# A change to a kernel

A Trainium2 kernel in raw Bass. Each change is traced through the code before it is run; then its result is given, and at the end why.

## The inputs

From the reference program:

~~~python
kernel_name = 'mk_gnn_preln_d4_gnn_r8_d6eeb2'
~~~

The reference program's inputs, by name, type and shape:

~~~text
x: float32 [1250, 512]
src: int32 [21250]
dst: int32 [21250]
edge_attr_128: float32 [21250, 128]
edge_weight: float32 [21250]
edge_weight1: float32 [21250, 1]
L0_gnn_W_self: float32 [512, 512]
L0_gnn_W_neigh: float32 [512, 512]
L0_gnn_bias: float32 [512]
L0_gnn_gamma: float32 [512]
L0_gnn_beta: float32 [512]
L1_gnn_W1: float32 [512, 256]
L1_gnn_b1: float32 [256]
L1_gnn_W2: float32 [256, 512]
L1_gnn_b2: float32 [512]
L2_gnn_W1: float32 [512, 640]
L2_gnn_b1: float32 [512]
L2_gnn_W2: float32 [512, 512]
L2_gnn_b2: float32 [512]
L2_gnn_W_ih: float32 [1536, 512]
L2_gnn_W_hh: float32 [1536, 512]
L2_gnn_b_ih: float32 [1536]
L2_gnn_b_hh: float32 [1536]
L2_gnn_gamma: float32 [512]
L2_gnn_beta: float32 [512]
L2_gnn_run_mean: float32 [512]
L2_gnn_run_var: float32 [512]
L3_gnn_W: float32 [512, 512]
L3_gnn_b: float32 [512]
~~~

## The kernel

This version passes the check below. Parts that the changes do not touch are left out, as marked.

~~~python
from contextlib import ExitStack
import numpy as np
import concourse.bass as bass
from concourse import mybir
F32 = mybir.dt.float32
I32 = mybir.dt.int32
F32R = mybir.dt.float32r
BF16 = mybir.dt.bfloat16
ALU = mybir.AluOpType
ACT = mybir.ActivationFunctionType
AX_X = mybir.AxisListType.X
P = 128
N = 1250
E = 21250
D = 512
DH = 256
DE = 128
NT = -(-N // P)
KT = D // P
# ... lines 20 to 25 left out
CELLS = NT * NT
# ... lines 27 to 30 left out
AW = CELLS * P
SPARE = 2
SPAN = 512 // (CELLS + 1)
SPANS = -(-J // SPAN)
# ... lines 35 to 39 left out
GROUP = 8
# ... lines 41 to 49 left out
def build_gnn(nc, x_in, src_in, dst_in, attr_in, w_in, w1_in, w_self, w_neigh, b0, gamma0, beta0,
# ... lines 51 to 64 left out
    ys_dram = nc.dram_tensor("ys", (P, NT * D), F32, kind="Internal").ap()
    adj3_dram = nc.dram_tensor("adj3", (P, AW), F32, kind="Internal").ap()
    w1e_dram = nc.dram_tensor("wt_w1e", (P, D), F32, kind="Internal").ap()
    with ExitStack() as ctx:
        def sb(name, shape, dt=F32):
            return ctx.enter_context(nc.sbuf_tensor(name, shape, dt))
        def sem(name):
            return ctx.enter_context(nc.semaphore(name))
        def sb_under(name, shape, dt):
            with nc.sbuf_tensor(name, shape, dt) as tensor:
                return tensor
        low = sb_under("low", [P, 4 * D + 4 * P], F32R)
        hot_dst = low[:, 4 * D:].rearrange("p (c f) -> p c f", c=4)
        low_part = low[:, 0:4 * D].rearrange("p (c f) -> p c f", c=4)
        parts3 = sb_under("parts3", [P, 2 * NT * D + 4 * NT * P], F32R)
        h3 = parts3[:, 0:2 * NT * D].rearrange("p (a s f) -> p a s f", a=2, s=NT)
        a3 = parts3[:, 2 * NT * D:].rearrange("p (b a s d) -> p b a s d", b=2, a=2, s=NT)
        def sb_behind(words, name, shape, dt):
            with nc.sbuf_tensor(name + "_before", [P, words], F32):
# ... lines 84 to 89 stand in the diff
        matrices = arena[:, 0:3 * AW].rearrange("p (m f) -> p m f", m=3)
        nodes = arena[:, 2 * AW:].rearrange("p (a t d) -> p a t d", a=3, t=NT)
        xs = nodes[:, 0]
        h = nodes[:, 1]
        g = arena[:, 2 * AW + 2 * NT * D:]
        ws_high = sb_under("ws_high", [P, 2, KT, D], F32R)
        ws = sb("ws", [P, 2, KT, D])
        high = sb_under("high", [P, 4, D], F32R)
        tiles = sb("tiles", [P, 4, D])
        vec = sb("vec", [P, 3, D])
        free = sb("free", [P, 2 * D + 2 * P])
        cellm = free[:, 0:CELL_CHUNKS * 4].rearrange("p (c w) -> p c w", c=CELL_CHUNKS)
        pay1 = sb("pay1", [P, J, 4])
        idx1 = sb("idx1", [P, J], I32)
        idx2 = sb("idx2", [P, J], I32)
        pay2 = sb("pay2", [P, J, 2])
        ident = sb("ident", [P, P])
        iota1 = sb("iota1", [P, P])
        ones = sb("ones", [P, 1])
# ... lines 109 to 146 left out
        assert scur[0] <= 2 * AW
# ... lines 148 to 167 left out
        before = temp(B1)
# ... lines 169 to 178 left out
        assert GROUP * P + GROUP // 2 * 3 * P <= arena.shape[1] - 3 * AW
        spare = arena[:, 3 * AW:]
# ... lines 181 to 195 left out
        hT = tiles[:, 0:2].rearrange("p b (k n) -> p b k n", k=KT)
# ... lines 197 to 201 left out
        w1_sb = ws[:, 1].rearrange("p k f -> p (k f)")[:, 0:KT * DH].rearrange("p (k f) -> p k f", k=KT)
        w2_sb = ws[:, 1].rearrange("p k f -> p (k f)")[:, KT * DH:KT * DH + 2 * D].rearrange("p (k f) -> p k f", k=2)
        r2 = g.rearrange("p (t f) -> p t f", t=NT)
        gru_w = adj[:, low.shape[1]:low.shape[1] + 6 * KT * D].rearrange("p (b k f) -> p b k f", b=6, k=KT)
        gru_end = low.shape[1] + 6 * KT * D
        acur = [gru_end]
        def adj_part(words):
            a = adj[:, acur[0]:acur[0] + words]
            acur[0] += words
            return a
        rows = adj_part(GROUP * D).rearrange("p (c f) -> p c f", c=GROUP)
        erow = adj_part(GROUP * EW).rearrange("p (c f) -> p c f", c=GROUP)
        erow_far = ws[:, 1].rearrange("p k f -> p (k f)")[:, 0:GROUP * EW].rearrange("p (c f) -> p c f", c=GROUP)
        erowT = adj_part(4 * P).rearrange("p (c f) -> p c f", c=4)
        w1e_sb = adj_part(D)
        def edge_rows(k, n=1):
            bank = erow if k % WIDE < GROUP else erow_far
            return bank[:, k % GROUP:k % GROUP + n]
        def lows(k):
# ... lines 221 to 227 stand in the diff
        assert acur[0] <= 2 * CELLS * P
        at3 = gru_end + 6 * D
        assert at3 >= parts3.shape[1] and at3 + 2 * NT * P <= vec2_start
        adj_part3 = adj[:, at3:at3 + 2 * NT * P].rearrange("p (b s d) -> p b s d", b=2, s=NT)
        b1_v, bx_v, by_v, bz_v, bw_v, cr_v, cz_v, cn_v = (vec2[:, k] for k in range(8))
        sc_v, sh_v = free[:, 0:D], free[:, D:2 * D]
        ering_high = sb_under("ering_high", [P, 2, D], F32R)
        ering = sb("ering", [P, COL, EW])
        assert over_rows + 9 * D <= vec2_start and low.shape[1] == (KT + 1) * D
        gru_high = [[ws_high[:, 0, k] for k in range(KT)],
                    [spare_high[:, 2 + k] for k in range(KT)],
                    [spare_high[:, n] for n in (0, 1, 6, 7)],
                    [ws_high[:, 1, k] for k in range(KT)],
                    [low[:, k * D:(k + 1) * D] for k in range(KT)],
                    [low[:, KT * D:(KT + 1) * D], spare_high[:, 8], ering_high[:, 0], ering_high[:, 1]]]
        loaded = sem("loaded")
        ends_loaded = sem("ends_loaded")
        edges_loaded = sem("edges_loaded")
# ... lines 246 to 265 left out
        for_act, act_read = sem("for_act"), sem("act_read")
        for_dve, dve_read = sem("for_dve"), sem("dve_read")
# ... lines 268 to 284 left out
        he_ready = sem("he_ready")
        he_stored = [sem(f"he_stored{k}") for k in range(4)]
        ye_stored = [sem(f"ye_stored{k}") for k in range(2)]
        z_loaded = [sem(f"z_loaded{k}") for k in range(2)]
        norm_ready = sem("norm_ready")
        ys_loaded = [sem(f"ys_loaded{k}") for k in range(2)]
        y_used = sem("y_used")
        high3, low3 = sem("high3"), sem("low3")
        p_loaded, w3_loaded = sem("p_loaded"), sem("w3_loaded")
        h_ready = sem("h_ready")
        w_loaded = sem("w_loaded")
        p_stored = [sem(f"p_stored{k}") for k in range(2)]
        g_ready = sem("g_ready")
        rows_passed = sem("rows_passed")
        g_landed = [sem(f"g_landed{k}") for k in range(GROUP)]
        erow_landed = [sem(f"erow_landed{k}") for k in range(WIDE // 4)]
        turned, turned_read = sem("turned"), sem("turned_read")
        hot_distance = sem("hot_distance")
        edge_mm, msg_added, high_ready, msg_ready = sem("edge_mm"), sem("msg_added"), sem("high_ready"), sem("msg_ready")
# ... lines 304 to 309 stand in the diff
        vec2_loaded = sem("vec2_loaded")
        gate_in, gate_out = sem("gate_in"), sem("gate_out")
        x_done = sem("x_done")
        stored = sem("stored")
        blocks = [("w1h", 0), ("hh0", 0), ("hh1", 1), ("hh2", 2), ("w3", 0), ("ih0", 0), ("ih1", 1), ("ih2", 2),
                  ("neigh", 0), ("self", 0)]
        PREFIX2_AFTER = 5
        DINV_AFTER = 5
        act_jobs = []
        for n, (name, third) in enumerate(blocks):
            act_jobs += [("w", n, k) for k in range(5 if n == 0 else KT)]
            if name[0:2] == "ih":
                act_jobs += [("m", third, k) for k in range(KT)] + [("c", third)]
        for t in range(NT + 1):
            act_jobs += ([("hsT", t)] if t < NT else []) + ([("zs", t - 1)] if t else [])
        act_jobs += ["deg0", "deg1"]
        h1_jobs = [("h1T", 0)]
        for t in range(NT):
            h1_jobs += ([("h1T", t + 1)] if t + 1 < NT else []) + [("g1", t)]
        act_jobs += h1_jobs + [("a1T", t) for t in range(NT)]
        act_jobs += [("h2T", t) for t in range(NT)]
        act_jobs += [("agg3T", t) for t in range(NT)]
        A = numbered(act_jobs)
# ... lines 333 to 340 left out
        dve_jobs += [("p2", t) for t in range(NT)]
        for t in range(NT):
            dve_jobs += [("hn", t), ("r", t), ("z", t), ("in", t)]
        dve_jobs += sums_then("agg3", "y3")
# ... lines 345 to 351 left out
        wj = {b: A[("w", b, KT - 1 if b else 4)] + 1 for b in range(len(blocks))}
        raw_src = {"w1h": w1_2, "ih0": w_ih, "ih1": w_ih, "ih2": w_ih, "hh0": w_hh, "hh1": w_hh,
                   "hh2": w_hh, "w3": w_3, "self": w_self, "neigh": w_neigh}
        def act_bank(job):
            return pb[A[job] % 4]
# ... lines 357 to 363 left out
        def store_weights(sp, n):
            sp.wait_ge(act_read, wj[n])
            if n == 0:
                sp.dma_start(w1e_dram, tiles[:, 0]).then_inc(wt_stored[0], 16)
            sp.dma_start(wt_dram[blocks[n][0]], ws[:, n % 2].rearrange("p k f -> p (k f)")).then_inc(wt_stored[n % 2], 16)
        @block.sync
        def _(sp):
# ... lines 371 to 388 left out
            for n, (name, third) in enumerate(blocks):
# ... lines 390 to 409 left out
                if blocks[n - 2][0][0:2] == "ih":
                    gate = blocks[n - 2][1]
                    sp.wait_ge(act_read, A[("c", gate)] + 1)
                    sp.dma_start(wt_dram[f"m{gate}"], m_out.rearrange("p k f -> p (k f)")).then_inc(m_stored, 16)
                    sp.dma_start(c_dram[gate], c_out).then_inc(m_stored, 16)
            for t in range(1, NT + 2):
                if t <= NT:
                    sp.wait_ge(act_read, A[("zs", t - 1)] + 1)
# ... lines 418 to 430 left out
            sp.wait_ge(for_dve, V[("ys", NT - 1)] + 1)
            for k in range(4):
                sp.wait_ge(he_stored[k], 16 * ((NT + 3 - k) // 4))
            sp.dma_start(ws[:].rearrange("p b k f -> p (b k f)"), z_dram[:, 0:2 * KT * D]).then_inc(z_loaded[0], 16)
# ... lines 435 to 449 left out
            edges3 = [0, NT * D, (NT + 2 * KT) * D, 2 * NT * D, AW]
# ... lines 451 to 473 left out
            sp.wait_ge(for_dve, V[("a1", NT - 1)] + 1)
# ... lines 475 to 481 left out
            sp.wait_ge(h_ready, 2 * NT)
# ... lines 483 to 496 left out
            for t in range(NT):
# ... lines 498 to 501 left out
                sp.wait_ge(dve_read, V[("p2", t)] + 1)
# ... lines 503 to 518 left out
            sp.wait_ge(for_dve, V[("hn", NT - 1)] + 1)
# ... lines 520 to 524 left out
            sp.dma_start(ws[:, 0].rearrange("p k f -> p (k f)"), wt_dram["w3"]).then_inc(w3_loaded, 16)
# ... lines 526 to 534 left out
        def _(pool):
# ... lines 536 to 642 left out
            pool.wait_ge(h_ready, 2 * NT)
# ... lines 644 to 653 left out
            def gather_quarter(i, q, prepare_next):
                pool.wait_ge(g_ready, WIDE // 4 * i + q + 1)
                passed()
                for k in range(4 * q, 4 * q + 4):
# ... lines 658 to 663 left out
                    nc.gpsimd.indirect_dma_start(rows[:, k, :], None, p_rows[:, :],
# ... lines 665 to 678 left out
        def _(act):
            def copy_job(job, dst, src=None):
                act.wait_ge(for_act, A[job] + 1)
                b = act_bank(job)
                nc.scalar.copy(dst, b[:, 0:src] if src else b[:]).then_inc(act_read, 1)
# ... lines 684 to 687 left out
            nc.scalar.copy(pay1[:, :, 2], wt_t)
            nc.scalar.copy(pay1[:, :, 3], w1t_t).then_inc(weights_copied, 1)
            for n in range(len(blocks)):
# ... lines 691 to 693 left out
                elif m >= 0:
                    act.wait_ge(for_act, A[("c", blocks[m][1])] + 1)
# ... lines 696 to 698 left out
                for k in range(KT):
                    copy_job(("w", n, k), ws[:, n % 2, k])
                if n == 0:
                    copy_job(("w", 0, 4), tiles[:, 0])
                if blocks[n][0][0:2] == "ih":
# ... lines 704 to 706 left out
                    for k in range(KT):
                        copy_job(("m", gate, k), m_out[:, k])
                    copy_job(("c", gate), c_out)
            def flat(t4):
                return t4.rearrange("p k n -> p (k n)")
            def one_hot_sources():
                def turn(i):
                    for q in range(TURN // 2):
                        at_least(act, block_done, TURN * i + 2 * q - 6)
                        for k in (2 * q, 2 * q + 1):
                            ins = nc.scalar.activation(ohs[:, k], iota1[:], ACT.Abs,
                                                       bias=cellm[:, bass.ds(TURN * i + k, 1), 0:1].rearrange("p a w -> p (a w)"))
                        ins.then_inc(src_distance, 1)
# ... lines 720 to 726 left out
            for t in range(NT):
                if t >= 2:
                    act.wait_ge(for_dve, V[("ys", t - 2)] + 1)
                copy_job(("hsT", t), flat(hT[:, t % 2]))
                if t + 2 < NT:
                    root(("he", t + 2), one_rstd[:])
                if t:
                    copy_job(("zs", t - 1), he[:, (t - 1) % 4])
            copy_job(("zs", NT - 1), he[:, (NT - 1) % 4])
# ... lines 736 to 738 left out
            copy_job("deg0", deg[:, 0:NT], NT)
# ... lines 740 to 743 left out
            for t in range(NT):
                if t == DINV_AFTER:
                    copy_job("deg1", deg[:, NT:2 * NT], NT)
# ... lines 747 to 754 left out
                if t == 2 * KT - 1:
                    act.wait_ge(for_dve, V[("y0", NT - 1)] + 1)
# ... lines 757 to 759 left out
                    nc.scalar.dma_start(ws[:, 0].rearrange("p k f -> p (k f)"), wt_dram["w1h"]).then_inc(p_loaded, 16)
                nc.scalar.activation(h[:, t], xs[:, t], ACT.Relu, bias=mv[:, t, 0:1], scale=rstd[:, t:t + 1]).then_inc(h_ready, 1)
                if t == DINV_AFTER:
                    root("dinv", dinv[:])
            for n, (kind, t) in enumerate(h1_jobs):
                if n == len(h1_jobs) - 2:
                    act.wait_ge(h_ready, NT)
                    nc.scalar.dma_start(vec[:, 0, 0:DH], b1_1.rearrange("(a f) -> a f", a=1).to_broadcast([P, DH])
                                        ).then_inc(vec_loaded, 16)
                    nc.scalar.dma_start(vec[:, 1], b2_1.rearrange("(a f) -> a f", a=1).to_broadcast([P, D])
                                        ).then_inc(vec_loaded, 16)
                if kind == "g1":
                    act.wait_ge(for_act, A[("g1", t)] + 1)
                    nc.scalar.activation(g1[:, t], act_bank(("g1", t))[:, 0:DH], ACT.Copy,
                                         scale=dinv[:, t:t + 1]).then_inc(act_read, 1)
                else:
                    if t >= 2:
                        act.wait_ge(for_act, A[("g1", t - 2)] + 1)
                    copy_job(("h1T", t), flat(hT[:, t % 2]))
            def turned1(t):
# ... lines 780 to 785 stand in the diff
                    turned1(t + 1)
                if t < NT - 1:
                    root(("n1", t), one_rstd[:])
                    root(("h2", t), one_rstd[:])
            act.wait_ge(for_dve, V[("a1", NT - 1)] + 1)
# ... lines 791 to 797 stand in the diff
                    root(("h2", NT - 1), one_rstd[:])
            def turned_copy(c, k):
                act.wait_ge(turned, c + 1)
                at_least(act, edge_mm, c - 3)
                nc.scalar.copy(erowT[:, k % 4], pb[k % 2][:, 0:P]).then_inc(turned_read, 1)
            def relu(c, k):
                act.wait_ge(msg_added, c + 1)
                at_least(act, summed, c - 3)
                row = rows[:, k % GROUP]
                nc.scalar.activation(row if k % 4 == WHOLE else high[:, k % 4], row, ACT.Relu).then_inc(high_ready, 1)
            def hot(c, k):
                act.wait_ge(turned, c + 1)
                nc.scalar.activation(hot_far[:, k % 2], iota1[:], ACT.Abs, bias=edge_rows(k)[:, 0, DE + 1:DE + 2]).then_inc(hot_distance, 1)
                at_least(act, summed, c - 3)
                act.wait_ge(hot_distance, c + 1)
                nc.scalar.activation(hot_dst[:, k % 4], hot_far[:, k % 2], ACT.Relu, bias=1.0, scale=-1.0).then_inc(hot_ready, 1)
            for c in range(4):
                turned_copy(c, c)
            hot(0, 0)
            relu(0, 0)
            def turn(i, n, last):
                for k in range(n):
# ... lines 820 to 829 left out
            def high_of_turned(kind, t):
                if t:
                    act.wait_ge(for_dve, V[("hn" if kind == "hgT" else "in", t - 1)] + 1)
                act.wait_ge(part_turned, 2 * t + (1 if kind == "hgT" else 2))
                nc.scalar.copy(high[:, 0 if kind == "hgT" else 2], part_bank(kind, t)[:]).then_inc(part_high, 1)
            def high_of_weights(b):
                for k in range(KT):
                    nc.scalar.copy(gru_high[b][k], gru_w[:, b, k]).then_inc(weight_high, 1)
            def high_matrix(t):
                act.wait_ge(adj3_loaded[t % 2], 16 * (t // 2 + 1))
                if t >= 2:
                    act.wait_ge(for_dve, V[("agg3", t - 2)] + 1)
                nc.scalar.copy(a3[:, t % 2, 0], adj_part3[:, t % 2]).then_inc(high3, 1)
            def high_rows(k):
                act.wait_ge(h_ready, 2 * NT + k + 1)
                nc.scalar.copy(h3[:, 0, k], h[:, k]).then_inc(high3, 1)
# ... lines 846 to 853 left out
            for t in range(NT):
                if t + 1 < NT:
                    high_of_turned("hgT", t + 1)
                for k in range(2):
                    act.wait_ge(gate_in, 3 * t + k + 1)
                    nc.scalar.activation(gates[:, k], gates[:, k], ACT.Sigmoid).then_inc(gate_out, 1)
                if t + 1 < NT:
                    high_of_turned("r2T", t + 1)
                if t == NT - 1:
                    act.wait_ge(for_dve, V[("in", t)] + 1)
                    high_matrix(0)
                act.wait_ge(gate_in, 3 * t + 3)
                nc.scalar.activation(gates[:, 2], gates[:, 2], ACT.Tanh).then_inc(gate_out, 1)
                if t == NT - 1:
                    for k in range(KT):
                        high_rows(k)
                root(("h3", t), one_rstd[:])
            for k in range(KT, NT):
                high_rows(k)
            high_matrix(1)
            high_matrix(2)
# ... lines 875 to 881 stand in the diff
                    high_matrix(t + 3)
                turned3(t + 1)
        @block.tensor
        def _(pe):
            def to_act(job):
                at_least(pe, act_read, A[job] - 3)
                return act_bank(job)
            def to_dve(job):
                at_least(pe, dve_read, V[job] - 3)
                return dve_bank(job)
            def turn_tile(job, tile):
                b = to_act(job)
                k = tile.shape[-1] // P
                for q in range(k):
                    ins = nc.tensor.transpose(b[:, q * P:(q + 1) * P], tile[:, q * P:(q + 1) * P], ident[:])
                ins.then_inc(for_act, 1)
            def sort_products(job, cols):
                b = to_dve(job)
                nc.tensor.matmul(b[:, 0:cols], tri, ptot[:, 0:cols], start=True, stop=True)
                nc.tensor.matmul(b[:, 128:128 + cols], onesq, ptot[:, 0:cols], start=True, stop=True).then_inc(for_dve, 1)
            def linear(job, parts, wide):
                b, done = (to_dve(job), for_dve) if job in V else (to_act(job), for_act)
                n = sum(x.shape[1] for x, _ in parts)
                m = 0
                for x, w in parts:
                    for k in range(x.shape[1]):
                        ins = nc.tensor.matmul(b[:, 0:wide], x[:, k], w[:, k], start=m == 0, stop=m == n - 1)
                        m += 1
                ins.then_inc(done, 1)
            def turn_weights(n):
                pe.wait_ge(raw_loaded[n % 2], 16 * (n // 2 + 1))
                for k in range(5 if n == 0 else KT):
                    b = to_act(("w", n, k))
                    f = (k * P) % 640
                    for o in range(KT):
                        ins = nc.tensor.transpose(b[:, o * P:(o + 1) * P], wst[:, n % 2, o, f:f + P], ident[:])
                    ins.then_inc(for_act, 1)
# ... lines 919 to 922 left out
            def count_span(g):
                n = columns(g) * B1
                for job, left in (("before", later[:, SPANS - 1 - g:SPANS - 1 - g + P]), ("total", ones_b)):
                    ins = nc.tensor.matmul(dve_bank(job)[:, 0:n], left, hot_span(g, columns(g)), start=g == 0, stop=g == SPANS - 1)
                    if g == SPANS - 1:
                        ins.then_inc(for_dve, 1)
            def rank_span(g):
                b = to_dve(("slot", g))
# ... lines 931 to 934 left out
                for part in (base_hi, base_lo):
                    ins = nc.tensor.matmul(b[:, 0:n * B1], row_of[:, g], part.unsqueeze(1).to_broadcast([P, n, B1]),
                                           start=False, stop=part is base_lo)
                ins.then_inc(for_dve, 1)
# ... lines 939 to 945 left out
            for n in range(len(blocks)):
# ... lines 947 to 953 left out
                if blocks[n][0][0:2] == "ih":
# ... lines 955 to 957 left out
                    pe.wait_ge(act_read, wj[n])
                    for k in range(KT + 1):
                        job = ("m", gate, k) if k < KT else ("c", gate)
                        b = to_act(job)
                        for o in range(KT):
                            left = w2_raw[:, o, k * P:(k + 1) * P] if k < KT else b2_wide[:, o]
                            ins = nc.tensor.matmul(b[:], left, ws[:, n % 2, o], start=o == 0, stop=o == KT - 1)
                        ins.then_inc(for_act, 1)
            pe.wait_ge(sorted_all, 1)
            b = to_dve("tables")
# ... lines 968 to 970 left out
            nc.tensor.matmul(b[0:1, 3 * P:4 * P], tabf[:, 3:4], ident[:], start=True, stop=True).then_inc(for_dve, 1)
# ... lines 972 to 984 left out
            turn_tile(("hsT", 0), he[:, 0])
            for t in range(NT):
                if t + 1 < NT:
                    pe.wait_ge(he_ready, t + 2)
                    turn_tile(("hsT", t + 1), he[:, (t + 1) % 4])
                pe.wait_ge(act_read, A[("hsT", t)] + 1)
                linear(("ys", t), [(hT[:, t % 2], ws[:, 1])], D)
                linear(("zs", t), [(hT[:, t % 2], ws[:, 0])], D)
# ... lines 993 to 995 left out
            def sum_neighbours(job, blocks_of, rows_of, wide):
                b = to_dve(job)
                for s in range(NT):
                    ins = nc.tensor.matmul(b[:, 0:wide], blocks_of[:, s], rows_of[:, s, 0:wide],
                                           start=s == 0, stop=s == NT - 1)
                ins.then_inc(for_dve, 1)
            def sum0(t, tiles_of):
                b = to_dve(("y0", t))
                for s in tiles_of:
                    ins = nc.tensor.matmul(b[:], matrix(0, t)[:, s], ws[:, s // KT, s % KT] if s < 2 * KT else h[:, s],
                                           start=s == 0, stop=s == NT - 1)
                if tiles_of[-1] == NT - 1:
                    ins.then_inc(for_dve, 1)
            def degrees(m):
                pe.wait_ge(deg_ready, m + 1)
                b = to_act(f"deg{m}")
                for t in range(NT):
                    ins = nc.tensor.matmul(b[:, t:t + 1], deg_parts[:, m, t], ones[:], start=True, stop=True)
                ins.then_inc(for_act, 1)
# ... lines 1015 to 1029 left out
            for t in range(NT):
                pe.wait_ge(h_ready, t + 1)
                turn_tile(("h1T", t), h[:, t])
                if t:
                    pe.wait_ge(act_read, A[("h1T", t - 1)] + 1)
                    linear(("g1", t - 1), [(hT[:, (t - 1) % 2], w1_sb)], DH)
            pe.wait_ge(act_read, A[("h1T", NT - 1)] + 1)
            linear(("g1", NT - 1), [(hT[:, (NT - 1) % 2], w1_sb)], DH)
            pe.wait_ge(act_read, A[("g1", NT - 1)] + 1)
            for t in range(NT):
                sum_neighbours(("x1", t), matrix(1, t), g1, DH)
            pe.wait_ge(x1_ready, NT)
            sum_neighbours(("a1", 0), matrix(1, 0), x1, DH)
            sum_neighbours(("a1", 1), matrix(1, 1), x1, DH)
            def turn1(t):
                pe.wait_ge(dve_read, V[("a1", t)] + 1)
                turn_tile(("a1T", t), a1[:, t % 2])
            turn1(0)
            for t in range(NT):
                if t + 2 < NT:
                    sum_neighbours(("a1", t + 2), matrix(1, t + 2), x1, DH)
                if t + 1 < NT:
# ... lines 1052 to 1066 stand in the diff
                c = WIDE * i + k
                pe.wait_ge(erow_landed[k // 4], 16 * i + 16)
                at_least(pe, turned_read, c - 1)
                nc.tensor.transpose(pb[k % 2][:, 0:P], edge_rows(k)[:, 0, 0:DE], ident[:]).then_inc(turned, 1)
            def m_edges(i, k):
                c = WIDE * i + k
                pe.wait_ge(turned_read, c + 1)
                at_least(pe, msg_added, c - 3)
                nc.tensor.matmul(e_bank(k)[:], erowT[:, k % 4], w1e_sb, start=True, stop=True).then_inc(edge_mm, 1)
            def s_edges(i, k):
                c = WIDE * i + k
                whole = k % 4 == WHOLE
                if whole:
                    pe.wait_ge(high_ready, c + 1)
                else:
                    pe.wait_ge(msg_ready, lows(WIDE) * i + lows(k + 1))
                pe.wait_ge(hot_ready, c + 1)
                if k % 2 == 0:
                    at_least(pe, sums_added, WIDE // 2 * i + k // 2 - 1)
                sums, hot = pb[4 + (k // 2) % 2][:], hot_dst[:, k % 4]
                if whole:
                    nc.tensor.matmul(sums, hot.bitcast(F32), rows[:, k % GROUP], start=False, stop=True).then_inc(summed, 1)
                else:
                    nc.tensor.matmul(sums, hot, high[:, k % 4], start=k % 2 == 0, stop=False)
# ... lines 1091 to 1112 left out
            def turn_part(kind, t, tile):
# ... lines 1114 to 1116 left out
                for q in range(KT):
                    ins = nc.tensor.transpose(b[:, q * P:(q + 1) * P], tile[:, q * P:(q + 1) * P], ident[:])
                ins.then_inc(part_turned, 1)
# ... lines 1120 to 1122 left out
            hg_parts = blocks4(high[:, 0]), blocks4(high[:, 1])
            at_parts = blocks4(high[:, 2]), blocks4(high[:, 3])
            def three_products(t, job, parts, b, first, last):
                bank = to_dve((job, t)) if first else dve_bank((job, t))
                for k in range(KT):
                    if t == 0:
                        pe.wait_ge(weight_low, KT * b + k + 1)
                    high_w, low_w = gru_high[b][k], gru_low[b][:, k]
                    nc.tensor.matmul(bank[:], parts[0][:, k], high_w, start=first and k == 0, stop=False)
                    nc.tensor.matmul(bank[:], parts[0][:, k], low_w, start=False, stop=False)
                    ins = nc.tensor.matmul(bank[:], parts[1][:, k], high_w, start=False, stop=last and k == KT - 1)
                if last:
                    ins.then_inc(for_dve, 1)
            turns2(0)
            for t in range(NT):
                if t + 1 < NT:
                    turns2(t + 1)
                pe.wait_ge(part_low, 2 * t + 1)
                three_products(t, "r", hg_parts, 0, True, False)
                three_products(t, "z", hg_parts, 1, True, False)
                three_products(t, "hn", hg_parts, 2, True, True)
                pe.wait_ge(part_low, 2 * t + 2)
# ... lines 1145 to 1151 stand in the diff
                for k in range(NT):
                    if t == 0:
                        pe.wait_ge(low3, k + 2)
                    for left, right in ((0, 0), (0, 1), (1, 0)):
                        ins = nc.tensor.matmul(b[:], a3[:, t % 2, left, k], h3[:, right, k], start=k == 0 and left + right == 0,
                                               stop=k == NT - 1 and left == 1)
                ins.then_inc(for_dve, 1)
            def turn3(t):
                pe.wait_ge(dve_read, V[("agg3", t)] + 1)
                turn_tile(("agg3T", t), tiles[:, 2 + t % 2])
            sum_neighbours3(0)
            sum_neighbours3(1)
            turn3(0)
            for t in range(NT):
                if t + 2 < NT:
# ... lines 1167 to 1174 stand in the diff
            def link(ins):
                chain[0] += 1
                ins.then_inc(step, 1)
                dve.wait_ge(step, chain[0])
            vts, vtt, vstt = nc.vector.tensor_scalar, nc.vector.tensor_tensor, nc.vector.scalar_tensor_tensor
            hz = h.rearrange("p t d -> p (t d)")
            zc = (CELL_CHUNKS + SPARE) * 4
            nc.vector.memset(hz[:, 0:zc], 0.0)
            nc.vector.memset(hz[:, zc:], 0.0).then_inc(zero_ready, 1)
            nc.vector.memset(ones_b, 1.0)
            dve.wait_ge(iota_ready, 1)
            nc.vector.tensor_copy(iob, iob_f[:, 0:104])
            vts(below, iob_f[:, 0:P], pidx[:, 0:1], None, ALU.is_gt)
            vts(later[:, 0:SPANS + P], iob_f[:, 0:SPANS + P], float(SPANS), None, ALU.is_ge)
            dve.wait_ge(ends_loaded, 16 * 4)
            vts(t_i, srci, 7, None, ALU.arith_shift_right)
            link(vts(t_j, dsti, 7, None, ALU.arith_shift_right))
            nc.vector.tensor_copy(st_f, t_i)
            link(nc.vector.tensor_copy(dt_f, t_j))
# ... lines 1194 to 1210 left out
            dve.wait_ge(for_dve, V["before"] + 1)
            nc.vector.tensor_reduce(before, whole(dve_bank("before")), AX_X, ALU.add).then_inc(dve_read, 1)
            dve.wait_ge(for_dve, V["total"] + 1)
# ... lines 1214 to 1220 left out
            link(vtt(offs, endp, nsup, ALU.subtract))
# ... lines 1222 to 1228 left out
            for n in range(len(BATCHES) - 1):
                c = slice(SPAN * BATCHES[n], min(SPAN * BATCHES[n + 1], J))
                for span in range(BATCHES[n], BATCHES[n + 1]):
                    k = min(SPAN, J - SPAN * span)
                    dve.wait_ge(for_dve, V[("slot", span)] + 1)
# ... lines 1234 to 1252 left out
            def places(buckets, bucket_of, chunks, unit, job, idx, tab_cols, width, ready):
# ... lines 1254 to 1261 left out
                vtt(ptot[:, 1:buckets], pcum[:, 1:buckets], pcum[:, 0:buckets - 1],
                    ALU.subtract).then_inc(totals_ready, 1)
                b = dve_bank(job)
                dve.wait_ge(for_dve, V[job] + 1)
# ... lines 1266 to 1271 left out
                link(vtt(offs[:, 0:buckets], endp[:, 0:buckets], nsup[:, 0:buckets], ALU.subtract))
# ... lines 1273 to 1275 left out
                link(vtt(offs[:, 0:buckets], offs[:, 0:buckets], pcum[:, 0:buckets], ALU.subtract))
                link(vtt(offs[:, 0:buckets], offs[:, 0:buckets], ptot[:, 0:buckets], ALU.add))
                ins = vts(offs[:, 0:buckets], offs[:, 0:buckets], -1.0, None, ALU.add)
                ins.then_inc(dve_read, 1)
                dve.wait_ge(dve_read, V[job] + 1)
                for lo in range(0, J, width):
                    c = slice(lo, lo + width)
                    part = sel[:, 0:buckets * width].rearrange("p (b j) -> p b j", b=buckets)
                    for q in range(buckets):
                        ins = vstt(part[:, q], csb[:, q, c], offs[:, q:q + 1], ohb[:, q, c], ALU.add, ALU.mult)
                    link(ins)
# ... lines 1287 to 1305 left out
            def layernorm(job, dst, src):
# ... lines 1307 to 1309 left out
                link(vts(dst, src, one_mv[:, 0:1], one_rstd[:], ALU.subtract, ALU.mult))
            def read(job, emit):
                dve.wait_ge(for_dve, V[job] + 1)
                emit(dve_bank(job)).then_inc(dve_read, 1)
                dve.wait_ge(dve_read, V[job] + 1)
            def norm0(t):
                if t >= 4:
                    dve.wait_ge(he_stored[t % 4], 16 * (t // 4))
                    dve.wait_ge(for_act, A[("hsT", t - 4)] + 1)
# ... lines 1319 to 1324 left out
            dve.wait_ge(for_dve, V["tables"] + 1)
# ... lines 1326 to 1345 left out
            dve.wait_ge(for_act, A[("hsT", NT - 1)] + 1)
# ... lines 1347 to 1386 left out
            for t in range(NT):
                ins = degree(0, t)
            ins.then_inc(deg_ready, 1)
# ... lines 1390 to 1393 left out
            dve.wait_ge(act_read, A["deg0"] + 1)
# ... lines 1395 to 1398 left out
            for t in range(NT):
# ... lines 1400 to 1407 left out
                link(vstt(y, y, one_mv[:, 0:1], vec[:, 1], ALU.subtract, ALU.mult))
# ... lines 1409 to 1415 left out
                vts(mv[:, t, 0:1], mv[:, t, 0:1], rstd[:, t:t + 1], -1.0, ALU.mult, ALU.mult).then_inc(norm_ready, 1)
                if t < 4:
                    ins = degree(1, 6 + t)
                    if t == 3:
                        ins.then_inc(deg_ready, 1)
                if t == DINV_AFTER:
                    dve.wait_ge(act_read, A["deg1"] + 1)
                    link(vts(dmask[:], deg[:, NT:2 * NT], 1.0, None, ALU.add))
                    inverse_root("dinv", dinv[:], vts(dinv[:], dmask[:], 2.0 ** -116, None, ALU.max))
                    link(vts(dmask[:], dmask[:], 0.0, None, ALU.is_gt))
                    link(vtt(dinv[:], dinv[:], dmask[:], ALU.mult))
            dve.wait_ge(vec_loaded, 80)
            for t in range(NT):
                x = x1[:, t]
                read(("x1", t), lambda b: vtt(x, b[:, 0:DH], g1[:, t], ALU.add))
                link(vstt(x, x, dinv[:, t:t + 1], vec[:, 0, 0:DH], ALU.mult, ALU.add))
                vts(x, x, 0.0, dinv[:, t:t + 1], ALU.max, ALU.mult).then_inc(x1_ready, 1)
            dve.wait_ge(x1_ready, NT)
            def sum1(t):
# ... lines 1435 to 1440 stand in the diff
                if t + 2 < NT:
                    sum1(t + 2)
                y = y1[:, t % 2]
                read(("y1", t), lambda b: vstt(y, b[:], dinv[:, t:t + 1], vec[:, 1], ALU.mult, ALU.add))
                link(nc.vector.tensor_tensor_reduce(h[:, t], y, y, 1.0, 0.0, ALU.mult, ALU.add, one_rstd[:]))
                inverse_root(("n1", t), one_rstd[:], vts(one_rstd[:], one_rstd[:], 1e-24, None, ALU.max))
# ... lines 1447 to 1454 stand in the diff
            dve.wait_ge(vec2_loaded, 16 * 11)
            link(vtt(bx_v, bx_v, vec[:, 0], ALU.add))
            vtt(by_v, by_v, vec[:, 1], ALU.add).then_inc(vec_folded, 1)
            dve.wait_ge(sums_clear, 1)
            def message(i, k):
                dve.wait_ge(edge_mm, WIDE * i + k + 1)
                dve.wait_ge(g_landed[k % GROUP], 16 * (2 * i + k // GROUP) + 16)
                row = rows[:, k % GROUP]
                vtt(row, e_bank(k)[:], row, ALU.add).then_inc(msg_added, 1)
            def low(i, k):
                if k % 4 == WHOLE:
                    return
                dve.wait_ge(high_ready, WIDE * i + k + 1)
                vstt(low_part[:, k % 4], rows[:, k % GROUP], 0.0, high[:, k % 4].bitcast(F32), ALU.max, ALU.subtract).then_inc(msg_ready, 1)
            def add_sums(i, q):
                n = WIDE // 2 * i + q
                at = table_values(dst_at[0:1, bass.ds(n, 1)], (NT - 1) * D)[0]
                dve.wait_ge(summed, 2 * n + 2)
                at_least(dve, sums_added, n)
                tile = g[:, bass.ds(at, D)]
                vtt(tile, pb[4 + q % 2][:], tile, ALU.add).then_inc(sums_added, 1)
            def turn(i, n, first, last):
                pairs = WIDE // 2
                for k in range(n):
                    if not last or k + 2 < n:
                        message(i + (k + 2) // WIDE, (k + 2) % WIDE)
                    if not last or k + 1 < n:
                        low(i + (k + 1) // WIDE, (k + 1) % WIDE)
# ... lines 1483 to 1489 left out
            low(0, 0)
# ... lines 1491 to 1494 left out
            def low_of_turned(kind, t):
                n = 0 if kind == "hgT" else 1
                dve.wait_ge(part_high, 2 * t + n + 1)
                vtt(high[:, 2 * n + 1], part_bank(kind, t)[:], high[:, 2 * n].bitcast(F32), ALU.subtract).then_inc(part_low, 1)
            def low_of_weights(b):
                for k in range(KT):
                    dve.wait_ge(weight_high, KT * b + k + 1)
                    vtt(gru_low[b][:, k], gru_w[:, b, k], gru_high[b][k].bitcast(F32), ALU.subtract).then_inc(weight_low, 1)
# ... lines 1503 to 1511 left out
            link(vtt(sh_v, sh_v, vec[:, 0], ALU.subtract))
            def low_matrix(t):
                dve.wait_ge(high3, A_LOW3[t])
                vtt(a3[:, t % 2, 1], adj_part3[:, t % 2], a3[:, t % 2, 0].bitcast(F32), ALU.subtract).then_inc(low3, 1)
            def low_rows(k):
                dve.wait_ge(high3, k + 2)
                vtt(h3[:, 1, k], h[:, k], h3[:, 0, k].bitcast(F32), ALU.subtract).then_inc(low3, 1)
            for t in range(NT):
# ... lines 1520 to 1532 left out
                link(vtt(factor, sc_v, z, ALU.subtract))
# ... lines 1534 to 1538 left out
                link(vtt(m, m, bz_v, ALU.add))
                vtt(n, n, m, ALU.add).then_inc(gate_in, 1)
                if t + 1 < NT:
                    low_of_turned("r2T", t + 1)
                if t == NT - 1:
                    low_matrix(0)
                dve.wait_ge(gate_out, 3 * t + 3)
                link(vtt(n, n, factor, ALU.mult))
                link(vtt(xs[:, t], xs[:, t], n, ALU.add))
                if t == NT - 1:
                    for k in range(KT):
                        low_rows(k)
                layernorm(("h3", t), h[:, t], xs[:, t])
                vts(h[:, t], h[:, t], 0.0, None, ALU.max).then_inc(h_ready, 1)
            dve.wait_ge(vec_loaded, 96)
            def sum3(t):
                if t >= 2:
                    dve.wait_ge(for_act, A[("agg3T", t - 2)] + 1)
                read(("agg3", t), lambda b: nc.vector.tensor_copy(tiles[:, 2 + t % 2], b[:]))
# ... lines 1558 to 1569 stand in the diff
                vtt(xs[:, t], xs[:, t], vec[:, 2], ALU.add).then_inc(x_done, 1)
_INS = ["x", "src", "dst", "edge_attr_128", "edge_weight", "edge_weight1", "L0_gnn_W_self", "L0_gnn_W_neigh",
        "L0_gnn_bias", "L0_gnn_gamma", "L0_gnn_beta", "L1_gnn_W1", "L1_gnn_b1", "L1_gnn_W2", "L1_gnn_b2",
        "L2_gnn_W1", "L2_gnn_b1", "L2_gnn_W2", "L2_gnn_b2", "L2_gnn_W_ih", "L2_gnn_W_hh", "L2_gnn_b_ih",
        "L2_gnn_b_hh", "L2_gnn_gamma", "L2_gnn_beta", "L2_gnn_run_mean", "L2_gnn_run_var", "L3_gnn_W", "L3_gnn_b"]
def kernel(**inputs):
    import numpy as _np
    import concourse.bacc as _bacc
    from concourse import mybir as _mybir
    from concourse.bass_utils import run_bass_kernel_spmd as _run
    nc = _bacc.Bacc("TRN2", target_bir_lowering=False, num_devices=1)
    arrays, args = {}, []
    for name in _INS:
        a = _np.ascontiguousarray(inputs[name])
        arrays[f"in_{name}_dram"] = a
        args.append(nc.dram_tensor(f"in_{name}_dram", a.shape, _mybir.dt.from_np(a.dtype), kind="ExternalInput").ap())
    args.append(nc.dram_tensor("out_0_dram", (N, D), _mybir.dt.float32, kind="ExternalOutput").ap())
    build_gnn(nc, *args)
    r = _run(nc, [arrays], core_ids=[0])
    return r.results[0]["out_0_dram"]
~~~

## The check

Each version is built for the chip and then run in the instruction-level simulator with its race detector on. The run must end, and the outputs must be finite and agree with the reference within bounds. A version can fail by a data race, a semaphore race, a deadlock, NaN or inf, wrong values, a read of memory that it has not written, or a refusal by the build. The simulator fills memory that was never written with NaN and refuses most reads of bytes that still belong to an earlier tile.

## Change 1, to the kernel above

~~~diff
--- before.py
+++ after.py
@@ -84,6 +84,8 @@
                 return sb_under(name, shape, dt)
         gru_low = [sb_behind(low.shape[1] + b * KT * D, f"gru_low{b}", [P, KT, D], F32R) for b in range(6)]
         over_rows = low.shape[1] + 6 * KT * D + 4 * D
+        turned_parts = sb_behind(low.shape[1] + 6 * KT * D, "turned_parts", [P, 2, 2, KT, P], F32R)
+        agg_low = sb_behind(2 * AW - 8 * D, "agg_low", [P, 2, KT, P], F32R)
         spare_high = sb_behind(over_rows, "spare_high", [P, 9, D], F32R)
         arena = sb("arena", [P, 2 * AW + 3 * NT * D])
         adj = arena[:, 0:2 * AW]
@@ -221,7 +223,9 @@
             return k - k // 4
         hot_far = free[:, 2 * D:2 * D + 2 * P].rearrange("p (c f) -> p c f", c=2)
         gates = rows[:, 0:4]
-        h2T = rows[:, 0:2].rearrange("p b (k n) -> p b k n", k=KT)
+        h2T_high, h2T_low = turned_parts[:, 0], turned_parts[:, 1]
+        w1h_high, w1h_low = gru_low[0], gru_low[1]
+        hT_high = high[:, 0:2].rearrange("p b (k n) -> p b k n", k=KT)
         acur[0] = 2 * AW - 8 * D
         vec2_start = acur[0]
         vec2 = adj_part(8 * D).rearrange("p (v f) -> p v f", v=8)
@@ -304,6 +308,8 @@
         hot_ready, summed, sums_added = sem("hot_ready"), sem("summed"), sem("sums_added")
         gru_loaded = sem("gru_loaded")
         weight_high, weight_low = sem("weight_high"), sem("weight_low")
+        p_high, p_low = sem("p_high"), sem("p_low")
+        w3_high, w3_low, agg_low_ready = sem("w3_high"), sem("w3_low"), sem("agg_low_ready")
         part_turned, part_high, part_low = sem("part_turned"), sem("part_high"), sem("part_low")
         b1_loaded = sem("b1_loaded")
         w1e_loaded = sem("w1e_loaded")
@@ -780,6 +786,9 @@
                 if t >= 2:
                     act.wait_ge(for_dve, V[("y1", t - 2)] + 1)
                 copy_job(("a1T", t), flat(a1T[:, t % 2]), DH)
+            act.wait_ge(p_loaded, 16)
+            for k in range(KT):
+                nc.scalar.copy(w1h_high[:, k], ws[:, 0, k]).then_inc(p_high, 1)
             turned1(0)
             for t in range(NT):
                 if t + 1 < NT:
@@ -791,7 +800,7 @@
             for t in range(NT):
                 if t >= 2:
                     act.wait_ge(for_dve, V[("p2", t - 2)] + 1)
-                copy_job(("h2T", t), flat(h2T[:, t % 2]))
+                copy_job(("h2T", t), flat(h2T_high[:, t % 2]))
                 if t == 0:
                     root(("n1", NT - 1), one_rstd[:])
                 if t == 2:
@@ -875,7 +884,10 @@
             def turned3(t):
                 if t >= 2:
                     act.wait_ge(for_dve, V[("y3", t - 2)] + 1)
-                copy_job(("agg3T", t), flat(hT[:, t % 2]))
+                copy_job(("agg3T", t), flat(hT_high[:, t % 2]))
+            act.wait_ge(w3_loaded, 16)
+            for k in range(KT):
+                nc.scalar.copy(ws_high[:, 1, k], ws[:, 0, k]).then_inc(w3_high, 1)
             turned3(0)
             for t in range(NT - 1):
                 if t + 3 < NT:
@@ -1052,15 +1064,20 @@
                     turn1(t + 1)
                 pe.wait_ge(act_read, A[("a1T", t)] + 1)
                 linear(("y1", t), [(a1T[:, t % 2], w2_sb)], D)
-            pe.wait_ge(p_loaded, 16)
-            for t in range(NT):
-                pe.wait_ge(h_ready, NT + t + 1)
-                turn_tile(("h2T", t), h[:, t])
+            def linear_parts(job, left_high, left_low, right_high, right_low):
+                b = to_dve(job)
+                for k in range(KT):
+                    nc.tensor.matmul(b[:], left_high[:, k], right_high[:, k], start=k == 0, stop=False)
+                    nc.tensor.matmul(b[:], left_high[:, k], right_low[:, k], start=False, stop=False)
+                    ins = nc.tensor.matmul(b[:], left_low[:, k], right_high[:, k], start=False, stop=k == KT - 1)
+                ins.then_inc(for_dve, 1)
+            for t in range(NT + 1):
+                if t < NT:
+                    pe.wait_ge(h_ready, NT + t + 1)
+                    turn_tile(("h2T", t), h[:, t])
                 if t:
-                    pe.wait_ge(act_read, A[("h2T", t - 1)] + 1)
-                    linear(("p2", t - 1), [(h2T[:, (t - 1) % 2], ws[:, 0])], D)
-            pe.wait_ge(act_read, A[("h2T", NT - 1)] + 1)
-            linear(("p2", NT - 1), [(h2T[:, (NT - 1) % 2], ws[:, 0])], D)
+                    pe.wait_ge(p_low, KT + t)
+                    linear_parts(("p2", t - 1), h2T_high[:, (t - 1) % 2], h2T_low[:, (t - 1) % 2], w1h_high, w1h_low)
             pe.wait_ge(w1e_loaded, 16)
             pe.wait_ge(dve_read, V[("p2", NT - 1)] + 1)
             def t_edges(i, k):
@@ -1145,7 +1162,6 @@
                 three_products(t, "r", at_parts, 3, False, True)
                 three_products(t, "z", at_parts, 4, False, True)
                 three_products(t, "in", at_parts, 5, True, True)
-            pe.wait_ge(w3_loaded, 16)
             def sum_neighbours3(t):
                 b = to_dve(("agg3", t))
                 pe.wait_ge(low3, A_LOW3[t])
@@ -1167,8 +1183,10 @@
                     sum_neighbours3(t + 2)
                 if t + 1 < NT:
                     turn3(t + 1)
-                pe.wait_ge(act_read, A[("agg3T", t)] + 1)
-                linear(("y3", t), [(hT[:, t % 2], ws[:, 0])], D)
+                if t == 0:
+                    pe.wait_ge(w3_low, KT)
+                pe.wait_ge(agg_low_ready, t + 1)
+                linear_parts(("y3", t), hT_high[:, t % 2], agg_low[:, t % 2], ws_high[:, 1], ws_high[:, 0])
         @block.vector
         def _(dve):
             chain = [0]
@@ -1435,6 +1453,9 @@
                 if t >= 2:
                     dve.wait_ge(for_act, A[("a1T", t - 2)] + 1)
                 read(("a1", t), lambda b: vtt(a1[:, t % 2], b[:, 0:DH], x1[:, t], ALU.add))
+            for k in range(KT):
+                dve.wait_ge(p_high, k + 1)
+                vtt(w1h_low[:, k], ws[:, 0, k], w1h_high[:, k].bitcast(F32), ALU.subtract).then_inc(p_low, 1)
             sum1(0)
             sum1(1)
             for t in range(NT):
@@ -1447,8 +1468,15 @@
                 link(vstt(xs[:, t], y, one_rstd[:], xs[:, t], ALU.mult, ALU.add))
                 layernorm(("h2", t), h[:, t], xs[:, t])
                 vts(h[:, t], h[:, t], 0.0, None, ALU.max).then_inc(h_ready, 1)
+            def low_h2(t):
+                dve.wait_ge(act_read, A[("h2T", t)] + 1)
+                vtt(h2T_low[:, t % 2], act_bank(("h2T", t))[:].rearrange("p (k n) -> p k n", k=KT),
+                    h2T_high[:, t % 2].bitcast(F32), ALU.subtract).then_inc(p_low, 1)
             dve.wait_ge(b1_loaded, 16)
-            for t in range(NT):
+            low_h2(0)
+            for t in range(NT):
+                if t + 1 < NT:
+                    low_h2(t + 1)
                 if t >= 2:
                     dve.wait_ge(p_stored[t % 2], 16 * (t // 2))
                 read(("p2", t), lambda b: vtt(tiles[:, 2 + t % 2], b[:], b1_v, ALU.add))
@@ -1558,12 +1586,22 @@
             for k in range(KT, NT):
                 low_rows(k)
             low_matrix(1)
+            def low_agg(t):
+                dve.wait_ge(act_read, A[("agg3T", t)] + 1)
+                vtt(agg_low[:, t % 2], act_bank(("agg3T", t))[:].rearrange("p (k n) -> p k n", k=KT),
+                    hT_high[:, t % 2].bitcast(F32), ALU.subtract).then_inc(agg_low_ready, 1)
             sum3(0)
             low_matrix(2)
+            for k in range(KT):
+                dve.wait_ge(w3_high, k + 1)
+                vtt(ws_high[:, 0, k], ws[:, 0, k], ws_high[:, 1, k].bitcast(F32), ALU.subtract).then_inc(w3_low, 1)
+            low_agg(0)
             sum3(1)
             for t in range(NT):
                 if t + 3 < NT:
                     low_matrix(t + 3)
+                if t + 1 < NT:
+                    low_agg(t + 1)
                 if t + 2 < NT:
                     sum3(t + 2)
                 read(("y3", t), lambda b: vtt(xs[:, t], b[:], xs[:, t], ALU.add))
~~~

### Trace

1. The hunks, in the diff's order.
 - Allocations: `turned_parts` and `agg_low`, both laid over the arena by `sb_behind`.
 - Aliases: `h2T_high`/`h2T_low` in `turned_parts`, `w1h_high`/`w1h_low` in `gru_low[0]`/`gru_low[1]`, `hT_high` in `high[:, 0:2]`.
 - Semaphores: `p_high`, `p_low`, `w3_high`, `w3_low`, `agg_low_ready`.
 - ACT: `p_loaded` wait and KT copies to `w1h_high` before `turned1(0)`.
 - ACT: the `h2T` copy now goes to `h2T_high`.
 - ACT: the `agg3T` copy goes to `hT_high`; KT copies of w3 go to `ws_high[:, 1]`.
 - PE: `linear_parts`; the p2 loop waits on `p_low` in place of `act_read`.
 - PE: the `w3_loaded` wait goes; y3 waits on `w3_low` and `agg_low_ready`.
 - DVE: `w1h_low` before `sum1(0)`; `low_h2` after the y1 loop and in the p2 loop; `low_agg` and the w3 low parts in layer 3.

2. Addresses. NT=10, KT=4, AW=12800, D=512, and `low` has 2560 words. `turned_parts` starts at 2560+12288=14848 and holds 2·2·4·128=2048 words, ending at 16896. These are `rows[:, 0:4]`, where the old `h2T` used `rows[:, 0:2]`. `agg_low` starts at 25600−4096=21504 with 1024 words, which is `vec2` rows 0 and 1 (`b1_v`, `bx_v`). Both stay inside the arena, so no space is added.

3. Are `b1_v` and `bx_v` still needed when `agg_low` is written? `b1_v` is read in the p2 loop; `bx_v` belongs to the GRU gates. `low_agg(0)` comes after the GRU loop on the same DVE queue, behind `link` waits and h3 work. That closes it.

4. Is `gru_low[0]` free when ACT fills `w1h_high`? It covers words 2560 to 4608, the bytes of `gru_w[:, 0]`. The definition of `matrix` and the SP line that loads `gru_w` are left out, so an overlap with an early load cannot be decided from the printed lines.

5. Layer 3 hazards. ACT writes `ws_high[:, 1, k]`, which is `gru_high[3]`, read by PE for "r". ACT has by then passed `act.wait_ge(for_dve, V[("in", t)] + 1)` at t=9, and "in" is PE's last GRU product, so those reads are finished. The same wait covers `high[:, 0:2]`. ACT waits on `w3_loaded` directly; DVE inherits it through `w3_high` and PE through `w3_low`.

6. Does a PSUM bank get overwritten while `low_agg(t)` reads it? Jobs agg3T(t) and agg3T(t+4) share a bank. PE issues `turn3(t+4)` in iteration t+3, after y3(t+2), which waited for `agg_low_ready` ≥ t+3. So `low_agg(t)` has finished. DVE also waits for `act_read` before it reads, so ACT and DVE do not meet on the bank, a pairing that the Trainium skill's PSUM page says collides. Closed. The h2T banks follow the same pattern through `p_low`.

7. Counts. `p_low` gets KT=4 increments from `w1h_low`, then one for each `low_h2`. PE waits `KT + t` before p2(t−1): for t=1 that is 5, so `low_h2(0)`; for t=5 it is 9, so `low_h2(4)`; for t=10 it is 14, so `low_h2(9)`. The numbers fit the data.

8. Do the early `p_high`/`p_low` waits block? ACT issues the load of `ws[:, 0]` itself before `h1_jobs` and waits for it before `turned1(0)`. DVE reaches `dve.wait_ge(p_high, k + 1)` after the x1 loop, and ACT needs nothing later from DVE to make these four copies. This part proceeds.

9. What can now hold back p2(0)? In the old code it waited only for `act_read` of h2T(0). Now it needs `p_low` ≥ 5. The fifth increment is `low_h2(0)`, printed after the DVE loop over y1, below `vts(h[:, t], h[:, t], 0.0, ...).then_inc(h_ready, 1)` of that loop. So DVE must finish all ten tiles of y1 first, the last `layernorm(("h2", 9), ...)` included.

10. Who supplies the last square roots? In ACT's turned loop the roots stand under `if t < NT - 1:` and so cover tiles 0 to 8 only. Tile 9's come from the h2T loop: `if t == 0: root(("n1", NT - 1), ...)`, and, under `if t == 2:`, `root(("h2", NT - 1), one_rstd[:])`.

11. Running ACT's h2T loop. At t=0, PE has turned h[0]; ACT copies and then does root n1(9). At t=1, PE has turned h[1]; ACT copies. At t=2, the first line is `act.wait_ge(for_dve, V[("p2", t - 2)] + 1)`, that is p2(0). Root h2(9) lies behind this wait and behind the copy of h2T(2).

12. Running PE. Trip t=0 turns h2T(0). Trip t=1 turns h2T(1), then waits `p_low` ≥ 5 before p2(0). PE cannot reach trip t=2, so h2T(2) is not turned either.

13. Running DVE. With root n1(9) given at ACT t=0, DVE normalises y1(9) and enters `layernorm(("h2", 9), ...)`. Its wait line is left out, but the printed last line of `layernorm` uses `one_rstd[:]`, which ACT's `root` for that job writes. DVE has to stop there until root h2(9), with `p_low` at 4.

14. Is there a way out of the ring? ACT at t=2 waits for p2(0) from PE; PE waits for `p_low`=5 from DVE; DVE waits for root h2(9) from ACT, behind its blocked wait. `p_low` has only two producers, `w1h_low` and `low_h2`, and both are on DVE. In the old code p2(0) and p2(1) needed only h2T copies, so ACT passed t=2 without DVE ending its y1 loop; the new `low_h2(0)` adds the closing edge. Issuing in another order is not possible, since each engine runs its own stream in order. The ring is closed on every schedule.

15. Weighing. The layer 3 additions and the bank reuse close; the `gru_w` overlap rests on unseen lines. The p2 ring is certain, and comes at h2T(2), before PE's `t_edges`. Even a possible overlap of `gru_low[0]` with a load ranks below it, being undecided. The forecast is that the run stops, with ACT, PE and DVE waiting on each other.

Verdict before the run: it deadlocks (chance of passing: 4 in 100).

### Result

The version deadlocked.

~~~text
DeadlockException: Deadlock detected!
simulate(): machine quiescent with 9 timeline(s) still parked — deadlock:
  Core 0: ACT waits for PE, PE waits for DVE, DVE waits for ACT.
  The program has branches, so an instruction said to be still to come may never run.
  Core 0: ACT is stuck at I-2878 (EventSemaphore, just before kernel.py:689): for_dve (Sem129) is 88 and must be >= 89. PE I-5116 (Matmult, kernel.py:1072) would add 1, but comes 12 instructions after I-5104, where PE is stuck; 69 more instructions would add to it.
  Core 0: PE is stuck at I-5104 (EventSemaphore, just before kernel.py:1070): p_low (Sem233) is 4 and must be >= 5. DVE I-8780 (TensorTensor, kernel.py:1473) would add 1, but comes 4 instructions after I-8773, where DVE is stuck; 9 more instructions would add to it.
  Core 0: DVE is stuck at I-8773 (Reciprocal, kernel.py:1323): root_ready (Sem125) is 50 and must be >= 51. ACT I-2881 (Activation, kernel.py:692) would add 1, but comes 2 instructions after I-2878, where ACT is stuck; 11 more instructions would add to it.
  Core 0: SP is stuck at I-307 (DMACopy, kernel.py:489): h_ready (Sem201) is 19 and must be >= 20. DVE I-8777 (TensorScalarPtr, kernel.py:1470) would add 1, but comes 2 instructions after I-8773, where DVE is stuck; 10 more instructions would add to it.
  Core 0: PL is stuck at I-2045 (Memset, kernel.py:650): h_read
~~~

## Trying a fix

Step 14 found this ring. `for_dve` at 88 below 89 is ACT waiting for p2(0), `p_low` at 4 below 5 is PE before p2(0), and `root_ready` at 50 below 51 is DVE waiting for root h2(9), which ACT issues only under `if t == 2:`.

~~~diff
--- before.py
+++ after.py
@@ -804,5 +804,5 @@
                 if t == 0:
                     root(("n1", NT - 1), one_rstd[:])
-                if t == 2:
+                if t == 1:
                     root(("h2", NT - 1), one_rstd[:])
             def turned_copy(c, k):
~~~

At t=1 ACT has met no wait for p2, and PE turns h2T(1) before it waits on `p_low`. Root h2(9) then lets DVE finish tile 9 and reach `low_h2(0)`, which frees p2(0). The order of the roots and copies stays as it was. The main risk is a fault hidden so far: `w1h_high` and `w1h_low` lie over `gru_w`, whose load is in lines left out. The printed layer 3 waits close. Chance of passing: 72 in 100.

The patched version passed the check.

The run confirms that the ring is open and that no fault behind it reached the check; it does not show that a chip agrees, since the patched version was not run on one. The patch cures the fault. The text before the run says that the order of the roots and copies stays as it was. That holds among the roots and among the copies, but root h2(9) now comes before the wait for p2(0) and before the copy of h2T(2). Against change 1 this gives nothing up, since there the copy of h2T(2) already waited for p2(0), which needs that root. Against the code before change 1, ACT can no longer copy h2T(2) before DVE has prepared root h2(9). By the printed lines the root could also stand at t=0, after root n1(9), which was not run. The body of `root` is left out, so what it waits for is taken from its uses and from the pass.

## Why change 1 failed

The deciding rule comes from the code and the message: each engine's stream runs in order, and each missing increment lies behind a blocked wait. Before the change, `pe.wait_ge(act_read, A[("h2T", t - 1)] + 1)` let p2(0) go ahead without the end of DVE's y1 loop. A chip would hang too (not run), since the Trainium skill's overview gives each engine its own instruction stream, synchronised only by semaphores.

The trace in hindsight. The forecast was right, and by the real cause. Step 14 decided it, closing the ring from steps 9 to 13. Steps 9 and 14 overstate one point: in the old code p2(0) did not wait only for the h2T copy, since PE also waited on `p_loaded`, on `h_ready` and, in `to_dve`, on `dve_read`. Those waits do not need DVE to end its y1 loop, so the ring stands. Step 13 leaned on a wait line that is left out. The message confirms the wait with DVE parked at a Reciprocal on `root_ready`; its line, 1323, is the one just above `def layernorm`, so it is not in the body of `layernorm`. That `h_ready` is 19 and must be 20 fits tile 9. Step 4 left open whether `gru_low[0]` overlaps a load of `gru_w`. The patched version keeps that placement and met no fault in the simulator, which settles it for the check but not for a chip. The layer 3 findings of steps 5 and 6 fit that pass as well.

To carry over. When a consumer's wait moves from one engine's copy to a later product of another engine, list what that other engine must finish first, and check that none of it is supplied from behind a wait on the consumer itself, such as a root deferred into the next loop.
